# A change to a kernel

A Trainium2 kernel in raw Bass. Each change is traced through the code before it is run; then its result is given, and at the end why.

## The inputs

The reference program's inputs, by name, type and shape:

~~~text
L0_attn_a_h: float32 [8, 512, 128]
L0_attn_a_Wqvk: float32 [128, 384]
L0_attn_a_Wo: float32 [128, 128]
L0_attn_b_Wq: float32 [128, 128]
L0_attn_b_bq: float32 [128]
L0_attn_b_Wdown: float32 [128, 32]
L0_attn_b_bdown: float32 [32]
L0_attn_b_Wup: float32 [32, 256]
L0_attn_b_bup: float32 [256]
L0_attn_b_Wout: float32 [128, 128]
L0_attn_b_bout: float32 [128]
L0_ffn_gate_w: float32 [128, 24]
L0_ffn_gate_b: float32 [24]
L0_ffn_w1: float32 [24, 128, 512]
L0_ffn_b1: float32 [24, 512]
L0_ffn_w2: float32 [24, 512, 128]
L0_ffn_b2: float32 [24, 128]
~~~

## The kernel

This version passes the check below. Parts that the changes do not touch are left out, as marked.

~~~python
import math
from contextlib import ExitStack
import concourse.bass as bass
from concourse import mybir
F32 = mybir.dt.float32
BF16 = mybir.dt.bfloat16
I32 = mybir.dt.int32
ALU = mybir.AluOpType
ACT = mybir.ActivationFunctionType
AX = mybir.AxisListType
P = 128
D = 128
BATCH, SEQ = 8, 512
TILES = BATCH * SEQ // P
TPB = SEQ // P
H, HD = 16, 8
QUADS = H // 4
# ... lines 18 to 23 left out
QS_RING, KT_RING, V_RING = 4, 4, 12
RING = 2 * TPB
EPS = 1e-5
NEG = -1e30
SLOTS = 6
HEADW = 64
HALF = 64
K48 = SLOTS * HD
LATENT = 32
NE, FF = 24, 512
FC = FF // P
GT = 4
TOKENS = TILES * P
REGION = TOKENS + P
DUMMY = NE * REGION
ROW_W = D + 2
STEP = 8
ROW_TILES = STEP * -(-((2 * TOKENS - NE) // P + NE) // STEP)
# ... lines 42 to 44 left out
def hybrid_layer(nc, h, Wqvk, Wo, gate_w, gate_b, w1, w2pack, b1, b2, Wq, bq, Wdown, bdown, Wup, bup, Wout, bout, out):
    ctx = ExitStack()
    with ctx:
        def sb(name, shape, dt=F32):
            return ctx.enter_context(nc.sbuf_tensor(name, shape, dt))
        def ps(name, shape, dt=F32):
            return ctx.enter_context(nc.psum_tensor(name, shape, dt))
        def sem(name):
            return ctx.enter_context(nc.semaphore(name))
        X = sb("X", [P, TILES, D])
        NHALF = sb("NHALF", [P, GT])
        ONE = sb("ONE", [P, 1])
        IDF = sb("IDF", [P, P])
        IDB = sb("IDB", [P, P], BF16)
# ... lines 59 to 63 left out
        WO = sb("WO", [D, D])
# ... lines 65 to 73 left out
        V = sb("V", [P, V_RING, H, HD + 1])
# ... lines 75 to 78 left out
        OS = sb("OS", [P, 2, SEQ])
        RS = sb("RS", [P, 4 * TPB])
        WV = sb("WV", [P, TPB, D])
        WVT = sb("WVT", [D, TPB, P])
        XG = sb("XG", [P, 2, GT, 2, ROW_W])
        XGT = sb("XGT", [D, GT, P])
# ... lines 85 to 89 left out
        GW = sb("GW", [D, NE])
        GB = sb("GB", [P, NE])
        ONER = sb("ONER", [1, P])
        UT = sb("UT", [P, P], BF16)
        ONESB = sb("ONESB", [P, P], BF16)
        STAT = sb("STAT", [P, GT, 6])
        MEAN = sb("MEAN", [P, RING, 2])
        RSD = sb("RSD", [P, RING])
        SHIFT = sb("SHIFT", [P, RING])
        STG = sb("STG", [P, GT, 6])
        MEG = sb("MEG", [P, GT, 2])
        RSG = sb("RSG", [P, GT])
        SHG = sb("SHG", [P, GT])
        RSG1 = sb("RSG1", [P, GT])
# ... lines 104 to 108 left out
        MSK = sb("MSK", [P, GT, NE], BF16)
# ... lines 110 to 122 left out
        ERF = sb("ERF", [ROW_TILES, 2])
        EJ = sb("EJ", [1, ROW_TILES], I32)
        RJ = sb("RJ", [1, ROW_TILES], I32)
# ... lines 126 to 133 left out
        XIT = sb("XIT", [D, 2, P])
# ... lines 135 to 137 left out
        HT = QT[:, :, :, :, :].rearrange("p a g s t -> p (a g s t)").bitcast(F32).rearrange("p (a c t) -> p a c t", a=2, c=FC)
# ... lines 139 to 141 left out
        YC = in_keys.rearrange("p (a k t d) -> p a k t d", a=4, k=2, t=GT)
# ... lines 143 to 146 left out
        f_var = sem("f_var")
        f_pow = sem("f_pow")
        f_rstd = sem("f_rstd")
        r_stat = sem("r_stat")
        r_var = sem("r_var")
        r_g1 = sem("r_g1")
        r_g2 = sem("r_g2")
# ... lines 154 to 159 stand in the diff
        r_xT = sem("r_xT")
        r_xTc = sem("r_xTc")
        r_lg = sem("r_lg")
        r_link = sem("r_link")
        r_mask = sem("r_mask")
# ... lines 165 to 189 left out
        f_yc = [[sem(f"f_yc{ph}{i}") for i in range(2 + 2 * ph)] for ph in range(2)]
        f_ysum = sem("f_ysum")
        f_done = sem("f_done")
# ... lines 193 to 195 left out
        GROUPS = TILES // GT
# ... lines 197 to 205 left out
        LT = sb("LT", [LATENT + 1, 2, P])
        QKR = in_keys[:, 0:16 * D].rearrange("p (a b h d) -> p a b h d", a=RING, b=2, h=H)
        VB = spent_qk[:, 0:8 * D].rearrange("p (a h d) -> p a h d", a=RING, h=H)
        PROD = weights[:, 8 * FF:16 * FF].rearrange("p (a h g d) -> p a h g d", a=2, h=H, g=H)
        ATT = spent_qk[:, 12 * D:16 * D].rearrange("p (a h g) -> p a h g", a=2, h=H)
# ... lines 211 to 217 stand in the diff
        b_w_in = sem("b_w_in")
        b_const = sem("b_const")
        b_xs = sem("b_xs")
        b_xsT = sem("b_xsT")
        b_xst = sem("b_xst")
        b_ql = sem("b_ql")
        b_lat = sem("b_lat")
        b_kv = sem("b_kv")
        b_qk = sem("b_qk")
        b_v = sem("b_v")
        b_prod = sem("b_prod")
        b_att = sem("b_att")
# ... lines 230 to 236 stand in the diff
        b_wvT = sem("b_wvT")
        b_wvt = sem("b_wvt")
        b_o = sem("b_o")
        b_x = sem("b_x")
        banks = [ps(f"bank{i}", [P, SEQ]) for i in range(8)]
# ... lines 242 to 246 left out
            n = math.prod(shape)
            x = psG[:, at:at + n]
            return x if len(shape) == 1 else x.rearrange("p (a b) -> p a b", a=shape[0])
        LG, CAND = choice(0, GT, NE), choice(9 * NE, GT, NE)
        O1H = [FIRST, choice(13 * NE, GT, NE)]
# ... lines 252 to 257 stand in the diff
        const_a = sem("const_a")
        const_ready = sem("const_ready")
        xn_done = sem("xn_done")
        xT_done = sem("xT_done")
        xT_copied = sem("xT_copied")
# ... lines 263 to 296 left out
        def wait(eng, semaphore, n):
            if not isinstance(n, int) or n > 0:
                eng.wait_ge(semaphore, n)
        def exists(T):
            return not isinstance(T, int) or 0 <= T < TILES
        def routed(n):
            return not isinstance(n, int) or 0 <= n < TILES // GT
# ... lines 304 to 343 left out
        def tiles_at(x, T, count=1):
            return x[:, bass.ds(T, count), :]
        def row_at(x, T):
            return x[:, bass.ds(T, 1), :].rearrange("p a d -> p (a d)")
        def group_stats(dve, n, T0, par, i):
            if i == 0:
                wait(dve, f_var, n)
            if i < 2:
                for t in range(2 * i, 2 * i + 2):
                    a = dve.bn_stats(STAT[:, t, :], row_at(X, T0 + t))
# ... lines 354 to 357 left out
            if i >= 2:
                a = dve.bn_aggr(MEAN[:, par * GT + i - 2, :], STAT[:, i - 2, :])
            if i == 5:
                a.then_inc(f_var, 1)
        def deviation(pool, n, stats, rsd, shift, var_done, power_done, done):
            pool.wait_ge(var_done, n + 1)
            pool.tensor_scalar(rsd, stats[:, :, 1], EPS, None, ALU.add).then_inc(power_done, 1)
            pool.tensor_scalar(shift, stats[:, :, 0], -1.0, None, ALU.mult).then_inc(power_done, 1)
            pool.wait_ge(power_done, n * 3 + 2)
            pool.tensor_tensor(rsd, rsd, NHALF[:, :], ALU.pow).then_inc(power_done, 1)
            pool.wait_ge(power_done, n * 3 + 3)
            pool.tensor_tensor(shift, shift, rsd, ALU.mult).then_inc(done, 1)
# ... lines 370 to 375 stand in the diff
            if i < 2:
                for t in range(2 * i, 2 * i + 2):
                    a = dve.bn_stats(STG[:, t, :], row_at(X, T0 + t))
                if i == 1:
                    a.then_inc(r_stat, 1)
            if i == 2:
                dve.wait_ge(r_stat, n + 1)
                wait(dve, r_xg, n)
            if i >= 2:
                a = dve.bn_aggr(MEG[:, i - 2, :], STG[:, i - 2, :])
            if i == 5:
                a.then_inc(r_var, 1)
        def route_deviation(pool, n):
            wait(pool, r_xg, n)
            deviation(pool, n, MEG, RSG[:, :], SHG[:, :], r_var, r_pow, r_rstd)
        def route_normalize(act, n, par, T0, t):
            if t == 0:
                wait(act, r_scat[par], 16 * GT * (n - par))
                act.wait_ge(r_rstd, n + 1)
            a = act.activation(XG[:, par, t, 0, 0:D], row_at(X, T0 + t), ACT.Identity, scale=RSG[:, t:t + 1],
                               bias=SHG[:, t:t + 1])
            if t == GT - 1:
                a.then_inc(r_xg, 1)
        def route_numbers(pool, n, par, T0):
            wait(pool, r_scat[par], 16 * GT * (n - par))
            pool.tensor_copy(XG_I[:, par, :, :, D + 1], tiles_at(DEST, T0, GT)).then_inc(r_number, 1)
        def route_transpose(pe, n, par):
            pe.wait_ge(r_xg, n + 1)
            wait(pe, r_pos, n)
            for t in range(GT):
                mm = pe.transpose(psG[:, t * P:(t + 1) * P], XG[:, par, t, 0, 0:D], IDF[:, :])
            mm.then_inc(r_xT, 1)
        def route_copy(act, n):
            act.wait_ge(r_xT, n + 1)
            act.activation(XGT[:, :, :], psG[:, :].rearrange("p (t c) -> p t c", t=GT), ACT.Copy).then_inc(r_xTc, 1)
        def route_second(act, n, par):
            act.wait_ge(r_xg, n + 1)
            act.activation(XG[:, par, :, 1, 0:D], XG[:, par, :, 0, 0:D], ACT.Copy).then_inc(r_xg2, 1)
        def route_logits(pe, n):
            pe.wait_ge(r_xTc, n + 1)
            for t in range(GT):
                mm = pe.matmul(psG[:, t * NE:(t + 1) * NE], XGT[:, t, :], GW[:, :], start=True, stop=True)
            mm.then_inc(r_lg, 1)
        def linker(dve, done, base):
            count = [0]
            def link(ins):
                count[0] += 1
                ins.then_inc(done, 1)
                dve.wait_ge(done, base + count[0])
# ... lines 425 to 429 left out
        def route_top(dve, n, i):
            k = 0 if i < 7 else 1
            wait(dve, r_link, R_LINKS * n + i)
            if i == 0:
                dve.wait_ge(r_lg, n + 1)
                a = dve.tensor_tensor(LG[:, :, :], psG[:, 0:GT * NE].rearrange("p (t e) -> p t e", e=NE), over_t(GB[:, :]), ALU.add)
            if i in (1, 7):
                a = dve.tensor_reduce(TOP[:, k, :], LG[:, :, :], AX.X, ALU.max)
            if i in (2, 8):
                a = dve.tensor_tensor(CAND[:, :, :], LG[:, :, :], over_e(TOP[:, k, :]), ALU.is_lt)
            if i in (3, 9):
                a = dve.scalar_tensor_tensor(CAND[:, :, :], CAND[:, :, :], float(NE), over_t(IOTA_E[:, :]), ALU.mult, ALU.add)
            if i in (4, 10):
                a = dve.tensor_reduce(IDX[:, :], CAND[:, :, :], AX.X, ALU.min)
            if i in (5, 11):
                a = dve.tensor_tensor(O1H[k][:, :, :], over_t(IOTA_E[:, :]), over_e(IDX[:, :]), ALU.is_equal)
            if i == 6:
                a = dve.scalar_tensor_tensor(LG[:, :, :], O1H[0][:, :, :], NEG, LG[:, :, :], ALU.mult, ALU.add)
            if i == 7:
                a = dve.tensor_reduce(TOP2, LG[:, :, :], AX.X, ALU.max)
            a.then_inc(r_link, 1)
            if i == 8:
                dve.tensor_tensor(TDIF[:, :], TOP2, TOP[:, 0, :], ALU.subtract).then_inc(r_top, 1)
            if i == 11:
                dve.wait_ge(r_link, R_LINKS * n + 12)
                dve.tensor_tensor(MSK[:, :, :], O1H[0][:, :, :], O1H[1][:, :, :], ALU.add).then_inc(r_mask, 1)
        def route_exp(act, n):
            act.wait_ge(r_top, n + 1)
            act.activation(EXPD[:, :], TDIF[:, :], ACT.Exp).then_inc(r_exp, 1)
        def route_ranks(pe, n):
            pe.wait_ge(r_mask, n + 1)
            for t in range(GT + 1):
                out_ = psG[:, (GT + t) * NE:(GT + t + 1) * NE]
                for b in range(t):
                    mm = pe.matmul(out_, ONESB[:, :], MSK[:, b, :], start=(b == 0), stop=(t == GT and b == t - 1))
                if t < GT:
                    mm = pe.matmul(out_, UT[:, :], MSK[:, t, :], start=(t == 0), stop=True)
            mm.then_inc(r_rank, 1)
        def route_rows(dve, n, par, i):
            wait(dve, r_link, R_LINKS * n + 12 + min(i, 3))
            if i == 0:
                dve.wait_ge(r_rank, n + 1)
                ranks = psG[:, GT * NE:2 * GT * NE].rearrange("p (t e) -> p t e", e=NE)
                dve.tensor_tensor(CAND[:, :, :], ranks, over_t(RUN[:, :]), ALU.add)
                dve.tensor_tensor(RANKS[:, :, :], ranks, over_t(RUN[:, :]), ALU.add).then_inc(r_link, 1)
                dve.wait_ge(r_exp, n + 1)
                dve.tensor_scalar(EXP1[:, :], EXPD[:, :], 1.0, None, ALU.add).then_inc(r_g1, 1)
            if i == 1:
                dve.tensor_tensor(RUN[:, :], RUN[:, :], psG[:, 2 * GT * NE:(2 * GT + 1) * NE], ALU.add)
                dve.tensor_tensor(O1H[0][:, :, :], O1H[0][:, :, :], CAND, ALU.mult)
                c = dve.tensor_tensor(O1H[1], O1H[1], RANKS[:, :, :], ALU.mult)
                c.then_inc(r_link, 1)
                dve.wait_ge(r_g1, n + 1)
                dve.reciprocal(XG[:, par, :, 0, D], EXP1[:, :]).then_inc(r_g2, 1)
            if i == 2:
                for k in range(2):
                    c = dve.tensor_reduce(POSF[:, :, k], O1H[k][:, :, :], AX.X, ALU.add)
                c.then_inc(r_link, 1)
                dve.wait_ge(r_g2, n + 1)
# ... lines 489 to 498 stand in the diff
                a = act.activation(row_at(X, T0 + t), row_at(X, T0 + t), ACT.Identity, scale=RSG1[:, t:t + 1], bias=SHG[:, t:t + 1])
            a.then_inc(r_xadd, 1)
        def route_keep(eng, n, par, T0):
            eng.tensor_tensor(tiles_at(X, T0, GT), tiles_at(X, T0, GT), XG[:, par, :, 0, 0:D], ALU.add).then_inc(r_xadd, 1)
        def route_settle(pool, n):
# ... lines 504 to 507 left out
        def route_send(pool, n, par, rows):
            for t, k in rows:
# ... lines 510 to 512 left out
        def expert_tables(dve, ph):
            link = linker(dve, e_link, E_LINKS * ph)
            dve.wait_ge(r_link, R_LINKS * GROUPS * (ph + 1))
            rows = slice(0, ROW_TILES)
            link(dve.tensor_tensor(CE[:, :], RUN[rows, :], RUN0[rows, :], ALU.subtract))
            dve.tensor_copy(PADR[:, :], RUN[0:1, :]).then_inc(e_pad, 1)
            link(dve.tensor_scalar(TI[:, :], CE[:, :], float(P - 1), None, ALU.add))
            link(dve.tensor_scalar(TI[:, :], TI[:, :], 7, None, ALU.arith_shift_right))
            link(dve.tensor_copy(TF[:, :], TI[:, :]))
            link(dve.tensor_tensor_scan(TEND[:, :], ONES_E[:, :], TF[:, :], 0.0, ALU.mult, ALU.add))
            link(dve.tensor_scalar(CMP[:, :], TEND[:, :], IOTA_J[:, :], None, ALU.is_le))
            dve.tensor_scalar(TF[:, :], TF[:, :], -float(P), float(REGION), ALU.mult, ALU.add)
            link(dve.tensor_reduce(ERF[:, 0:1], CMP[:, :], AX.X, ALU.add))
            link(dve.tensor_tensor(CMP[:, :], CMP[:, :], TF[:, :], ALU.mult))
            link(dve.tensor_reduce(ERF[:, 1:2], CMP[:, :], AX.X, ALU.add))
            dve.scalar_tensor_tensor(ERF[:, 1:2], IOTA_J[:, :], float(P), ERF[:, 1:2], ALU.mult, ALU.add).then_inc(e_flat, 1)
# ... lines 529 to 533 left out
        def numbers(eng, name, table, most, count=STEP):
            regs = [eng.alloc_register(f"{name}{u}") for u in range(count)]
            def read(j0):
                eng.load(regs, table[0:1, bass.ds(j0, count)])
                return [eng.snap(r, min_val=0, max_val=most) for r in regs]
            return read
        def over_rows(eng, body, head=None):
# ... lines 541 to 544 left out
            with eng.Fori(1, rounds - 1) as i:
# ... lines 546 to 556 left out
        def sent_before(eng, ph, j, u, back):
            if not (isinstance(j, int) and j < back and ph == 0):
                v = (u - back) % STEP
                eng.wait_ge(f_ys[v], per_buffer(ph, j - back, v, 1))
        def pad_rows(eng, ph, half):
            name = f"end{ph}{half}_"
            ends = numbers(eng, name, PADR, DUMMY - P, NE // 2)
            for r in ends(half * NE // 2):
                eng.dma_start(rows_in[bass.ds(r, P), :], PAD[:, :]).then_inc(e_padded, 16)
        def fetch(eng, ph, g, k):
            buffers = len(f_yc[ph])
            before = ph * GROUPS + max(g + 1 - buffers, 0)
            if before > 0:
                eng.wait_ge(f_done, before)
            eng.dma_start(YC[:, 4 - buffers + g % buffers, k, :, :],
                          rows_out_v[:, k, g * GT:(g + 1) * GT, :]).then_inc(f_yc[ph][g % buffers], 16)
        def experts_sp(sp, ph):
# ... lines 574 to 581 left out
            def load(j, u, first):
                sent_before(sp, ph, j, u, STEP)
                e, r = now["experts"][u], now["rows"][u]
                sp.dma_start(XI[:, u, :], rows_in[bass.ds(r, P), :]).then_inc(f_load[u], 16)
                sp.dma_start(W1[:, u, :], w1[bass.ds(e, 1), :, :].rearrange("a p n -> (a p) n")).then_inc(f_load[u], 16)
            experts, rows = numbers(sp, f"sp_expert{ph}_", EJ, NE - 1), numbers(sp, f"sp_row{ph}_", RJ, DUMMY)
            over_rows(sp, load, lambda j: {"experts": experts(j), "rows": rows(j)})
            def send_group(g):
                sp.wait_ge(f_done, GROUPS + g + 1)
                sp.dma_start(out_v[:, g * GT:(g + 1) * GT, :], X[:, g * GT:(g + 1) * GT, :]).then_inc(out_sent, 16)
# ... lines 592 to 602 left out
        def experts_pool(pool, ph):
            base = ph * ROW_TILES
            def body(j, u, first):
                pool.wait_ge(f_y, base + j + 1)
                wait(pool, e_settled, base + j)
                pool.tensor_tensor(SETTLE[:, 0:1], ONE[:, :], ONE[:, :], ALU.mult).then_inc(e_settled, 1)
# ... lines 609 to 612 left out
        def experts_act(act, ph):
# ... lines 614 to 619 left out
            def gelu(j, u, first):
                e = now["experts"][u]
                act.wait_ge(f_up, base + j + 1)
                for c in range(FC):
                    a = act.activation(HT[:, u % 2, c, :], psH[u % 2][:, c * P:(c + 1) * P], ACT.Gelu,
                                       bias=B1[:, bass.ds(e * FC + c, 1)])
# ... lines 626 to 633 left out
        def experts_pe(pe, ph):
            base = ph * ROW_TILES
            def turn(j, u, first):
                pe.wait_ge(f_load[u], per_buffer(ph, j, u, 2))
                pe.transpose(psXI[u % 2][:, 0:P], XI[:, u, 0:D], IDF[:, :]).then_inc(f_xiT, 1)
            def up(j, u, first):
                pe.wait_ge(f_xit, base + j + 1)
                for c in range(FC):
                    mm = pe.matmul(psH[u % 2][:, c * P:(c + 1) * P], W1[:, u, c * P:(c + 1) * P], XIT[:, u % 2, :],
                                   start=True, stop=True)
                mm.then_inc(f_up, 1)
            def down(j, u, first):
# ... lines 646 to 649 left out
                for c in range(FC):
                    mm = pe.matmul(psY[u % 2][:, 0:D], HT[:, u % 2, c, :],
                                   W2[:, bass.ds(e, 1), c * D:(c + 1) * D].rearrange("p a d -> p (a d)"),
                                   start=(c == 0), stop=(c == FC - 1))
                mm.then_inc(f_down, 1)
# ... lines 655 to 661 left out
            for i in range(2):
                mm = pe.matmul(psG[0:1, i * P:i * P + ROW_TILES], ERF[:, i:i + 1], IDF[0:ROW_TILES, 0:ROW_TILES],
                               start=True, stop=True)
            mm.then_inc(e_turned, 1)
# ... lines 666 to 672 left out
        def combine(eng, ph, g, par):
            n = ph * GROUPS + g
            x = tiles_at(X, GT * g, GT)
            buffers = len(f_yc[ph])
            y = YC[:, 4 - buffers + par]
            wait(eng, f_done, n)
            eng.wait_ge(f_yc[ph][par], (g - par) * (32 // buffers) + 32)
            eng.tensor_tensor(y[:, 0], y[:, 0], y[:, 1], ALU.add).then_inc(f_ysum, 1)
            eng.wait_ge(f_ysum, n + 1)
            eng.tensor_tensor(x, x, y[:, 0], ALU.add).then_inc(f_done, 1)
        def experts_dve(dve, ph):
            base = ph * ROW_TILES
            def xi_copy(j, u, first):
                dve.wait_ge(f_xiT, base + j + 1)
                dve.tensor_copy(XIT[:, u % 2, :], psXI[u % 2][:, 0:P]).then_inc(f_xit, 1)
            def gated(j, u, first):
                e = now["experts"][u]
                dve.wait_ge(f_down, base + j + 1)
                dve.tensor_tensor(YB[:, u % 2, :], psY[u % 2][:, 0:D], B2R[:, bass.ds(e * D, D)], ALU.add).then_inc(f_biased, 1)
                sent_before(dve, ph, j, u, 4)
                dve.wait_ge(f_biased, base + j + 1)
                dve.tensor_scalar(Y[:, u % 4, :], YB[:, u % 2, :], XI[:, u, D:D + 1], None, ALU.mult).then_inc(f_y, 1)
# ... lines 695 to 704 left out
            dve.wait_ge(r_xadd, GROUPS * (ph + 1))
# ... lines 706 to 713 left out
        def attb_pool(pool):
            def products(T, s):
                par, heads = s % 2, H // 4
                q, k = (QKR[:, s, i] for i in range(2))
                pool.wait_ge(b_qk, 2 * (T + 1))
                wait(pool, b_att, T - 1)
                for a in range(0, H, heads):
                    pool.tensor_tensor(PROD[:, par, a:a + heads], q[:, a:a + heads].unsqueeze(2).broadcast_to([P, heads, H, HD]),
                                       k.unsqueeze(1).broadcast_to([P, heads, H, HD]), ALU.mult).then_inc(b_prod, 1)
# ... lines 723 to 745 stand in the diff
                pe.wait_ge(b_xs, T + 1)
                wait(pe, b_v, T - 1)
                pe.transpose(psP[s % 2][:, 0:P], XS[:, s % 2, :], IDF[:, :]).then_inc(b_xsT, 1)
            def queries(T, s):
                ps_ = psP[s % 2]
# ... lines 751 to 757 left out
            def turn_out(T, s):
                pe.wait_ge(b_wv, T + 1)
                wait(pe, b_x, T)
                pe.transpose(psF[:, 0:P], BWV[:, s % 2, :], IDF[:, :]).then_inc(b_wvT, 1)
            def project_out(T, s):
                pe.wait_ge(b_wvt, T + 1)
                pe.matmul(psF[:, 0:D], BWVT[:, s % 2, :], BO_W[:, :], start=True, stop=False)
                pe.matmul(psF[:, 0:D], ONER[:, :], BO_B[:, :], start=False, stop=True).then_inc(b_o, 1)
            def total(T, s, half):
                if half == 0:
                    pe.wait_ge(b_p2, T + 1)
                    wait(pe, b_wv, T - 1)
                for v in range(half * H // 2, (half + 1) * H // 2):
# ... lines 771 to 776 stand in the diff
                if exists(T - 1):
                    total(T - 1, (s - 1) % RING, 0)
                if exists(T + 3):
                    turn_in(T + 3, (s + 3) % RING)
                if exists(T - 2):
                    turn_out(T - 2, (s - 2) % RING)
                if s % GT == 1 and routed(g - 2):
# ... lines 784 to 786 left out
                if exists(T + 3):
                    queries(T + 3, (s + 3) % RING)
                if exists(T - 1):
                    total(T - 1, (s - 1) % RING, 1)
                if exists(T + 3):
# ... lines 792 to 797 stand in the diff
                act.wait_ge(b_xsT, T + 1)
                act.activation(XST[:, s % 2, :], psP[s % 2][:, 0:P], ACT.Copy).then_inc(b_xst, 1)
            def latents(T, s):
                act.wait_ge(b_ql, T + 1)
                act.activation(LT[0:LATENT, s % 2, :], psP[s % 2][0:LATENT, D:D + P], ACT.Identity, bias=BD_B[:, :]).then_inc(b_lat, 1)
            def copies(T, s):
                ps_ = psP[s % 2]
                kv = ps_[:, 2 * D:4 * D].rearrange("p (h c) -> p h c", h=H)
                act.wait_ge(b_kv, T + 1)
                wait(act, b_prod, 4 * (T - 7))
                act.activation(QKR[:, s, 0], ps_[:, 0:D].rearrange("p (h c) -> p h c", h=H), ACT.Copy, scale=float(HD) ** -0.5).then_inc(b_qk, 1)
                act.activation(QKR[:, s, 1], kv[:, :, 0:HD], ACT.Copy).then_inc(b_qk, 1)
                wait(act, b_p2, T - 7)
                act.activation(VB[:, s], kv[:, :, HD:2 * HD], ACT.Copy).then_inc(b_v, 1)
            def normalize(T, s, g):
                if s % GT == 0:
                    act.wait_ge(f_rstd, GROUPS + g + 1)
                act.activation(XS[:, s % 2, :], row_at(X, T), ACT.Identity, scale=RSD[:, s:s + 1],
# ... lines 816 to 826 stand in the diff
                if s % GT == 2 and routed(g - 2):
                    keep_scaled(act, GROUPS + g - 2, GT * (g - 2))
                if exists(T):
                    exps(T, s)
                if exists(T + 2):
# ... lines 832 to 834 left out
                if exists(T - 2):
                    act.wait_ge(b_wvT, T - 1)
                    act.activation(BWVT[:, s % 2, :], psF[:, 0:P], ACT.Copy).then_inc(b_wvt, 1)
                if s % GT == 1 and routed(g - 2):
                    route_copy(act, GROUPS + g - 2)
                if exists(T + 3):
                    latents(T + 3, (s + 3) % RING)
                if exists(T + 4):
                    normalize(T + 4, (s + 4) % RING, g + 1)
                if s % GT == 0 and routed(g - 2):
                    for t in range(GT):
# ... lines 846 to 851 stand in the diff
            def tile_at(x, T):
                return x[:, bass.ds(T, 1), :].rearrange("p a d -> p (a d)")
            def slot(T, s, g):
                V = (s - 1) % RING
                if exists(T):
# ... lines 857 to 864 stand in the diff
                if exists(T - 3):
                    dve.wait_ge(b_o, T - 2)
# ... lines 867 to 882 stand in the diff
                    wait(dve, b_wvT, T - 3)
                    dve.tensor_tensor(BWV[:, s % 2, :].rearrange("p (h d) -> p h d", h=H),
                                      psS[s % 2][:, 0:D].rearrange("p (h d) -> p h d", h=H),
                                      ARS[:, s % 2, :].unsqueeze(2).broadcast_to([P, H, HD]), ALU.mult).then_inc(b_wv, 1)
                if s % GT == 0 and routed(g - 3):
                    for i in range(4):
                        route_rows(dve, GROUPS + g - 3, (g - 3) % 2, i)
                if s % GT == 1 and 1 <= g + 2 < GROUPS:
# ... lines 891 to 905 stand in the diff
            combine(dve, 0, 0, 0)
# ... lines 907 to 912 stand in the diff
        def _(sp):
            for b in range(BATCH):
                sp.dma_start(X[:, b * TPB:(b + 1) * TPB, :], h_v[:, b * TPB:(b + 1) * TPB, :]).then_inc(x_in[b], 16)
            sp.dma_start(WQ[:, :], Wqvk).then_inc(w_in, 16)
            sp.dma_start(WO[:, :], Wo).then_inc(w_in, 16)
# ... lines 918 to 927 left out
        def split_parts(pool, u):
            q, k = (QK[:, u // QUADS % 2, i, u % QUADS].rearrange("p t (h d) -> p (t h) d", d=HD) for i in range(2))
            qs, ks = (m[:, :, 0:K48].rearrange("p h (c d) -> p h c d", c=SLOTS) for m in (QS[:, u % QS_RING], KS[:, u % 2]))
            rq, rk = (R1[:, i, :].rearrange("p (h d) -> p h d", h=H) for i in range(2))
            def spread(x, n):
                return x.unsqueeze(2).broadcast_to([P, H, n, HD])
            def ones(n):
                return ONE[:, :].unsqueeze(2).unsqueeze(3).broadcast_to([P, H, n, HD])
# ... lines 936 to 938 left out
            pool.tensor_tensor(qs[:, :, 0:3, :], spread(q, 3), ones(3), ALU.mult).then_inc(hi_done, 1)
            pool.tensor_tensor(ks[:, :, 2:5, :], spread(k, 3), ones(3), ALU.mult).then_inc(hi_done, 1)
# ... lines 941 to 944 left out
            pool.tensor_tensor(qs[:, :, 3:6:2, :], spread(rq, 2), ones(2), ALU.mult).then_inc(mid_done, 1)
            pool.tensor_tensor(ks[:, :, 0:6:5, :], spread(rk, 2), ones(2), ALU.mult).then_inc(mid_done, 1)
# ... lines 947 to 949 left out
        def normalize(pool, T):
            r = T % RING
            if T % GT == 0:
                pool.wait_ge(f_rstd, T // GT + 1)
            wait(pool, xT_done, T)
            pool.tensor_scalar(XN[:, :], row_at(X, T), MEAN[:, r, 0:1], RSD[:, r:r + 1], ALU.subtract,
                               ALU.mult).then_inc(xn_done, 1)
        @block.gpsimd
        def _(pool):
            pool.memset(NHALF[:, :], -0.5).then_inc(const_a, 1)
            pool.memset(ONE[:, :], 1.0).then_inc(const_a, 1)
            pool.memset(IDF[:, :], 0.0).then_inc(const_a, 1)
# ... lines 962 to 970 left out
            for m in (IDF, IDB):
# ... lines 972 to 978 left out
            halves = (slice(0, HALF), slice(HALF, P))
            pool.wait_ge(const_ready, count[0])
            for rows in halves:
                mark(RA[rows, :], HALF, ALU.is_ge, NEG, 0, -1, 1)
                mark(RB[rows, :], HALF, ALU.is_ge, NEG, 0, 1, -1)
                for half in range(2):
                    mark(LA[rows, half, :], P, ALU.not_equal, 1.0, HALF * half, -1, 1)
                    mark(LB[rows, half, :], P, ALU.not_equal, 1.0, HALF * half, -1, 1)
# ... lines 987 to 992 left out
            for rows in halves:
                mark(RA[rows, :], HALF, ALU.not_equal, NEG, 1 - HALF, 0, 1)
                mark(LA[rows, 1, 0:HALF], HALF, ALU.not_equal, 1.0, 1 - HALF, 0, 1)
                mark(RB[rows, :], HALF, ALU.not_equal, NEG, 0, 0, 1)
                mark(LB[rows, 0, HALF:P], HALF, ALU.not_equal, 1.0, 0, 0, 1)
            pool.wait_ge(const_ready, count[0])
            ffn_consts_pool(pool)
            for u in range(-AHEAD - 1, UNITS + 10):
                if unit(u + SPLIT_AHEAD):
                    split_parts(pool, u + SPLIT_AHEAD)
                for g in range(GROUPS):
                    if u == 4 * g + 7:
                        route_deviation(pool, g)
                    if u == max(4 * g - 8, -AHEAD - 1):
                        group_deviation(pool, g, g % 2)
                if exists(u + AHEAD + 1):
                    normalize(pool, u + AHEAD + 1)
                for g in range(GROUPS):
                    if u == 4 * g + 8:
                        route_numbers(pool, g, g % 2, GT * g)
# ... lines 1013 to 1022 left out
        def _(pe):
            def rows_of(j):
                return slice(HEADW * (j % 2), HEADW * (j % 2) + HEADW)
            def x_transpose(T):
# ... lines 1027 to 1031 left out
                pe.transpose(psM[:, 0:P], XN[:, :], IDF[:, :]).then_inc(xT_done, 1)
# ... lines 1033 to 1035 left out
            def transposes(src, done):
                for g in range(2):
                    for t in range(TPB):
                        mm = pe.transpose(psT[:, g, t, :], src[:, 4 * t + 2 * g:4 * t + 2 * g + 2, :], IDB[:, :])
                mm.then_inc(done, 1)
# ... lines 1041 to 1052 left out
            def mask(diagonals, rows, left, right, m, done):
                for half in range(2):
                    mm = pe.matmul(diagonals[:, :, HALF * half:HALF * half + HALF], left[rows, half, :],
                                   right[rows, :].unsqueeze(1).broadcast_to([HALF, m, HALF]), start=False,
                                   stop=(half == 1), skip_group_check=True)
                mm.then_inc(done, 1)
            def scoresA(n, u, k):
# ... lines 1060 to 1069 left out
                for i, (j, t, at) in enumerate(parts):
                    rows = slice(HEADW * (j % 2), HEADW * (j % 2) + K48)
                    pe.matmul(bank[:, at:at + (t + 1) * P], QT[rows, u % 2, j // 2, t, :],
                              KT[rows, u % KT_RING, j // 2, 0:t + 1, :], start=(i == 0), stop=False, skip_group_check=True)
                mask(diagonals, rows_of(k), LA, RA, diagonals.shape[1], scoresA_done)
            def scoresB(m, u, k):
# ... lines 1076 to 1085 left out
                for i, (j, t, at) in enumerate(parts):
                    rows = slice(HEADW * (j % 2), HEADW * (j % 2) + K48 + 2)
                    pe.matmul(bank[:, at:at + (TPB - t) * P], KT[rows, u % KT_RING, j // 2, t, :],
                              QT2[rows, u % 2, j // 2, t:TPB, :], start=(i == 0), stop=False, skip_group_check=True)
                mask(diagonals, rows_of(k), LB, RB, diagonals.shape[1], scoresB_done)
            def pv(u, piece):
# ... lines 1092 to 1096 left out
                for t, q0, q1 in (((0, 0, 256),), ((0, 256, 512),), ((1, 128, 512),), ((3, 384, 512), (2, 256, 512)))[piece]:
                    for j in range(4):
# ... lines 1099 to 1106 left out
                        mm = pe.matmul(psO[32 * j:32 * j + HD + 1, q0:q1], V[:, (T0 + t) % V_RING, 4 * (u % QUADS) + j, :], p_,
                                       start=(piece == 0), stop=(t == 2), skip_group_check=True)
                if piece == 3:
                    mm.then_inc(pv_done, 1)
            def o_transposes(u):
# ... lines 1112 to 1115 left out
                for t in range(TPB):
                    mm = pe.transpose(psM[:, t * P:(t + 1) * P], OS[:, u % 2, t * P:(t + 1) * P], IDF[:, :])
                mm.then_inc(oT_done, 1)
            def wv_transposes(b):
                pe.wait_ge(wv_done, QUADS * (b + 1))
                for t in range(TPB):
                    mm = pe.transpose(psM[:, t * P:(t + 1) * P], WV[:, t, :], IDF[:, :])
                mm.then_inc(wvT_done, 1)
            def out_project(b):
                pe.wait_ge(wvT_copied, b + 1)
                for t in range(TPB):
                    mm = pe.matmul(psM[:, t * P:(t + 1) * P], WVT[:, t, :], WO[:, :], start=True, stop=True)
                mm.then_inc(wo_done, 1)
# ... lines 1129 to 1169 left out
            pe.wait_ge(b_x, TILES)
            experts_pe(pe, 1)
        @block.scalar
        def _(act):
            def xT_copy(T):
                act.wait_ge(xT_done, T + 1)
                act.activation(XT[:, :], psM[:, 0:P], ACT.Copy).then_inc(xT_copied, 1)
            def qkv_copy(T):
# ... lines 1178 to 1180 left out
                act.activation(QK[:, b % 2, :, :, T % TPB, :],
                               psM[:, :].rearrange("p (i q c) -> p i q c", i=4, q=QUADS)[:, 0:3:2], ACT.Copy).then_inc(qk_copied, 1)
                act.activation(V[:, T % V_RING, :, 0:HD], psM[:, D:2 * D].rearrange("p (h d) -> p h d", h=H),
                               ACT.Copy).then_inc(v_copied, 1)
            def qT_copy(u):
                act.wait_ge(qT_done, u + 1)
                act.activation(QT[:, u % 2], psT, ACT.Copy).then_inc(qT_copied, 1)
            def kT_copy(u):
                act.wait_ge(kT_done, u + 1)
                act.activation(KT[:, u % KT_RING], psT, ACT.Copy).then_inc(kT_copied, 1)
            def exps(m, u, k):
# ... lines 1192 to 1194 left out
                act.activation(PT[:, m % PT_SLOTS, :], psB[m % 2][:, :], ACT.Exp, scale=float(D) ** -0.5).then_inc(exp_done, 1)
            def o_copy(u):
                act.wait_ge(pv_done, u + 1)
                wait(act, oT_done, u - 1)
                act.activation(OS[:, u % 2, :], psO[:, :], ACT.Copy).then_inc(o_copied, 1)
            def wvT_copy(b):
                act.wait_ge(wvT_done, b + 1)
                act.activation(WVT[:, :, :], psM[:, :].rearrange("p (t c) -> p t c", t=TPB), ACT.Copy).then_inc(wvT_copied, 1)
# ... lines 1203 to 1232 left out
        def _(dve):
# ... lines 1234 to 1236 left out
            def maxes(n, u, k):
                bank, par = psA[n % 2], u % 2
                dve.wait_ge(scoresA_done, n + 1)
                if k < 4:
                    a = dve.tensor_reduce(NM[:, par, 3, k:k + 1], bank[:, :], AX.X, ALU.max, negate=True)
                elif k < 8:
                    a = dve.tensor_reduce(PX[:, par, k - 4, :], bank[:, :].rearrange("p (m t) -> p m t", m=4), AX.X, ALU.max)
                else:
                    a = dve.tensor_reduce(NM[:, par, 1, k - 8:4:2], bank[:, :].rearrange("p (m t) -> p m t", m=2), AX.X, ALU.max,
                                          negate=True)
                a.then_inc(max_done, 1)
            def m_parts(u):
# ... lines 1249 to 1251 left out
                dve.tensor_reduce(NM[:, par, 2, :], PX[:, par, :, 0:3], AX.X, ALU.max, negate=True)
                dve.tensor_reduce(NM[:, par, 0, :], PX[:, par, :, 3:4], AX.X, ALU.max, negate=True).then_inc(nm_done, 1)
                dve.wait_ge(nm_done, u + 1)
                dve.wait_ge(qT_done, u + 1)
                dve.tensor_reduce(qs[:, :, K48], m.unsqueeze(2), AX.X, ALU.max).then_inc(m_hi_done, 1)
                dve.wait_ge(m_hi_done, 2 * u + 1)
                dve.tensor_reduce(NMH[:, par].rearrange("p t h -> p (t h)"), qs[:, :, K48:K48 + 1], AX.X, ALU.max,
                                  negate=True).then_inc(m_hi_done, 1)
                dve.wait_ge(m_hi_done, 2 * u + 2)
                with nc.allow_low_precision(reason="the rest of the maximum behind its first bf16 part"):
                    dve.tensor_reduce(qs[:, :, K48 + 1], NMP[:, par].rearrange("p i t h -> p (t h) i"), AX.X,
                                      ALU.add).then_inc(m_done, 1)
            def weigh(u):
# ... lines 1265 to 1268 left out
                dve.reciprocal(rs, o[:, :, :, HD]).then_inc(rs_done, 1)
# ... lines 1270 to 1272 left out
                dve.tensor_tensor(WV[:, :, 32 * q:32 * q + 32].rearrange("p t (j d) -> p t j d", j=4), o[:, :, :, 0:HD],
                                  rs.unsqueeze(3).broadcast_to([P, TPB, 4, HD]), ALU.mult).then_inc(wv_done, 1)
            def add_attention(b):
                dve.wait_ge(wo_done, b + 1)
                dve.tensor_tensor(tiles_at(X, TPB * b, TPB), tiles_at(X, TPB * b, TPB),
                                  psM[:, :].rearrange("p (t c) -> p t c", t=TPB), ALU.add).then_inc(x1_done, 1)
            def slot(n, u, k):
# ... lines 1280 to 1289 left out
                for g in range(2, GROUPS):
                    j = n - STEPS * (4 * g - 9)
                    if j in LN_J:
                        if j == 2:
                            dve.wait_ge(x_in[g], 16)
                        if j == 5:
                            dve.wait_ge(f_rstd, g - 1)
                            dve.wait_ge(xn_done, GT * (g - 1))
                        group_stats(dve, g, GT * g, g % 2, LN_J[j])
                for g, j in routes(n):
                    if j in STATS_J:
                        if j == 5:
                            dve.wait_ge(x1_done, g + 1)
                        route_stats(dve, g, GT * g, STATS_J[j])
                    if j in TOP_J:
                        route_top(dve, g, TOP_J[j])
# ... lines 1306 to 1308 left out
            dve.memset(V[:, :, :, HD], 1.0).then_inc(const_v, 1)
# ... lines 1310 to 1325 left out
            for g in range(GROUPS):
                combine(dve, 1, g, g % len(f_yc[1]))
_OUTS = [((BATCH, SEQ, D), 'float32')]
def kernel(**inputs):
# ... lines 1330 to 1359 left out
    for i, (shape, dtype) in enumerate(_OUTS):
# ... lines 1361 to 1365 left out
~~~

## The check

Each version is built for the chip and then run in the instruction-level simulator with its race detector on. The run must end, and the outputs must be finite and agree with the reference within bounds. A version can fail by a data race, a semaphore race, a deadlock, NaN or inf, wrong values, a read of memory that it has not written, or a refusal by the build. The simulator fills memory that was never written with NaN and refuses most reads of bytes that still belong to an earlier tile.

## Change 1, to the kernel above

~~~diff
--- before.py
+++ after.py
@@ -154,6 +154,10 @@
         r_pow = sem("r_pow")
         r_rstd = sem("r_rstd")
         r_more = sem("r_more")
+        f_eps = sem("f_eps")
+        r_eps = sem("r_eps")
+        bf_pow = sem("bf_pow")
+        br_pow = sem("br_pow")
         r_xg = sem("r_xg")
         r_xg2 = sem("r_xg2")
         r_xadd = sem("r_xadd")
@@ -211,7 +215,7 @@
         AMX = sb("AMX", [P, 2, H])
         spent_qs = QS[:, :, :, :].rearrange("p r t c -> p (r t c)").bitcast(F32)
         PROD2 = [x.rearrange("p (g h d) -> p g h d", g=H, h=H) for x in (weights[:, 16 * FF:20 * FF], spent_qs)]
-        ASUM = sb("ASUM", [P, H])
+        ASUM = sb("ASUM", [P, 2, H])
         ARS = sb("ARS", [P, 2, H])
         BWV = spent_o[:, 4 * D:6 * D].rearrange("p (a d) -> p a d", a=2)
         BWVT = spent_o[:, 6 * D:8 * D].rearrange("p (a t) -> p a t", a=2)
@@ -230,7 +234,6 @@
         b_max = sem("b_max")
         b_ex = sem("b_ex")
         b_p2 = sem("b_p2")
-        b_red2 = sem("b_red2")
         b_sum = sem("b_sum")
         b_rs = sem("b_rs")
         b_wv = sem("b_wv")
@@ -252,6 +255,7 @@
         TOP2, IDX, POSF = choice(17 * NE, GT), choice(GT * NE, GT), choice(GT * NE, GT, 2)
         psXI, psH, psY = banks[0:2], banks[2:4], banks[4:6]
         psP, psF, psS = banks[0:2], banks[2], banks[4:6]
+        psY2 = [x[:, 2 * D:4 * D].rearrange("p (t d) -> p t d", t=2) for x in psS]
         EX = [banks[i][:, 0:H * H].rearrange("p (h g) -> p h g", h=H) for i in (3, 6)]
         x_in = [sem(f"x_in{b}") for b in range(BATCH)]
         w_in = sem("w_in")
@@ -370,6 +374,21 @@
         def group_deviation(pool, n, par):
             group = slice(par * GT, (par + 1) * GT)
             deviation(pool, n, MEAN[:, group, :], RSD[:, group], SHIFT[:, group], f_var, f_pow, f_rstd)
+        def add_eps(dve, n, stats, var_done, done):
+            dve.wait_ge(var_done, n + 1)
+            dve.tensor_scalar(stats[:, :, 0], stats[:, :, 0], -1.0, None, ALU.mult)
+            dve.tensor_scalar(stats[:, :, 1], stats[:, :, 1], EPS, None, ALU.add).then_inc(done, 1)
+        def power(pool, n, stats, rsd, shift, eps_done, power_done, done):
+            pool.wait_ge(eps_done, n - GROUPS + 1)
+            pool.tensor_tensor(rsd, stats[:, :, 1], NHALF[:, :], ALU.pow).then_inc(power_done, 1)
+            pool.wait_ge(power_done, n - GROUPS + 1)
+            pool.tensor_tensor(shift, stats[:, :, 0], rsd, ALU.mult).then_inc(done, 1)
+        def group_power(pool, n, par):
+            group = slice(par * GT, (par + 1) * GT)
+            power(pool, n, MEAN[:, group, :], RSD[:, group], SHIFT[:, group], f_eps, bf_pow, f_rstd)
+        def route_power(pool, n):
+            wait(pool, r_xg, n)
+            power(pool, n, MEG, RSG[:, :], SHG[:, :], r_eps, br_pow, r_rstd)
         def route_stats(dve, n, T0, i):
             if i == 0:
                 wait(dve, r_var, n)
@@ -489,10 +508,10 @@
                 dve.tensor_tensor(XG[:, par, :, 1, D], EXPD[:, :], XG[:, par, :, 0, D], ALU.mult).then_inc(r_gate, 1)
             if i == 3:
                 dve.tensor_copy(POS[:, par, :, :], POSF[:, :, :]).then_inc(r_pos, 1)
-        def keep_more(pool, n):
-            wait(pool, r_xadd, n)
-            pool.wait_ge(r_rstd, n + 1)
-            pool.tensor_scalar(RSG1[:, :], RSG[:, :], 1.0, None, ALU.add).then_inc(r_more, 1)
+        def keep_more(dve, n):
+            wait(dve, r_xadd, n)
+            dve.wait_ge(r_rstd, n + 1)
+            dve.tensor_scalar(RSG1[:, :], RSG[:, :], 1.0, None, ALU.add).then_inc(r_more, 1)
         def keep_scaled(act, n, T0):
             act.wait_ge(r_more, n - GROUPS + 1)
             for t in range(GT):
@@ -723,23 +742,18 @@
             def slot(T, s, g):
                 if exists(T + 1):
                     products(T + 1, (s + 1) % RING)
-                if s % GT == 0:
-                    if 1 <= g + 1 < GROUPS:
-                        group_deviation(pool, GROUPS + g + 1, (g + 1) % 2)
-                    if routed(g - 2):
-                        route_numbers(pool, GROUPS + g - 2, g % 2, GT * (g - 2))
-                    if 2 <= g + 2 < GROUPS:
-                        combine(pool, 0, g + 2, g % 2)
+                if s % GT == 0 and 1 <= g + 1 < GROUPS:
+                    group_power(pool, GROUPS + g + 1, (g + 1) % 2)
+                if s % GT == 3 and routed(g - 1):
+                    route_power(pool, GROUPS + g - 1)
+                if s % GT == 0 and routed(g - 2):
+                    route_numbers(pool, GROUPS + g - 2, g % 2, GT * (g - 2))
                 if s % GT == 1 and routed(g - 3):
                     route_settle(pool, GROUPS + g - 3)
-                if s % GT == 3 and routed(g - 1):
-                    wait(pool, r_xadd, GROUPS + g - 1)
-                    route_deviation(pool, GROUPS + g - 1)
-                    keep_more(pool, GROUPS + g - 1)
                 if s % GT > 0 and routed(g - 3):
                     rows = (((0, 0), (0, 1), (1, 0)), ((1, 1), (2, 0), (2, 1)), ((3, 0), (3, 1)))[s % GT - 1]
                     route_send(pool, GROUPS + g - 3, (g - 3) % 2, rows)
-            group_deviation(pool, GROUPS, 0)
+            group_power(pool, GROUPS, 0)
             over_eights(slot)
         def attb_pe(pe):
             def turn_in(T, s):
@@ -771,6 +785,15 @@
                     mm = pe.matmul(psS[s % 2][:, 0:D], IDF[:, :], PROD2[s % 2][:, v, :, :], start=(v == 0), stop=(v == H - 1))
                 if half == 1:
                     mm.then_inc(b_sum, 1)
+            def gather(m):
+                y = YC[:, 2 + m % 2]
+                pe.wait_ge(f_yc[0][m % 2], (m - m % 2) * 16 + 32)
+                pe.wait_ge(f_done, m)
+                for a in range(2):
+                    t = slice(2 * a, 2 * a + 2)
+                    for i, rows in enumerate((y[:, 0, t], y[:, 1, t], tiles_at(X, GT * m + 2 * a, 2))):
+                        mm = pe.matmul(psY2[a], IDF[:, :], rows, start=(i == 0), stop=(i == 2))
+                mm.then_inc(f_ysum, 1)
             def slot(T, s, g):
                 if s % GT == 0 and routed(g - 3):
                     route_ranks(pe, GROUPS + g - 3)
@@ -792,6 +815,8 @@
                     keys(T + 3, (s + 3) % RING)
                 if s % GT == 1 and routed(g - 2):
                     route_logits(pe, GROUPS + g - 2)
+                if s % GT == 3 and 2 <= g + 3 < GROUPS:
+                    gather(g + 3)
             over_eights(slot)
         def attb_act(act):
             def turned_in(T, s):
@@ -816,11 +841,17 @@
                                bias=SHIFT[:, s:s + 1]).then_inc(b_xs, 1)
             def exps(T, s):
                 act.wait_ge(b_max, T + 1)
-                wait(act, b_red2, T - 1)
+                wait(act, b_rs, T - 1)
                 wait(act, b_p2, T - 1)
                 for h in range(H):
-                    a = act.activation(EX[s % 2][:, h, :], ATT[:, s % 2, h, :], ACT.Exp, bias=AMX[:, s % 2, h:h + 1])
+                    a = act.activation(EX[s % 2][:, h, :], ATT[:, s % 2, h, :], ACT.Exp, bias=AMX[:, s % 2, h:h + 1],
+                                       accum_out=ASUM[:, s % 2, h:h + 1])
                 a.then_inc(b_ex, 1)
+            def gathered(m):
+                act.wait_ge(f_ysum, m + 1)
+                for a in range(2):
+                    c = act.activation(tiles_at(X, GT * m + 2 * a, 2), psY2[a], ACT.Copy)
+                c.then_inc(f_done, 1)
             def slot(T, s, g):
                 if s % GT == 0 and routed(g - 3):
                     route_exp(act, GROUPS + g - 3)
@@ -846,6 +877,8 @@
                         route_normalize(act, GROUPS + g - 2, g % 2, GT * (g - 2), t)
                 if s % GT == 1 and routed(g - 2):
                     route_second(act, GROUPS + g - 2, g % 2)
+                if s % GT == 0 and 2 <= g + 2 < GROUPS:
+                    gathered(g + 2)
             normalize(0, 0, 0)
             over_eights(slot)
         def attb_dve(dve):
@@ -857,8 +890,6 @@
                     dve.wait_ge(b_prod, 4 * (T + 1))
                     wait(dve, b_ex, T - 1)
                     dve.tensor_reduce(ATT[:, s % 2], PROD[:, s % 2], AX.X, ALU.add).then_inc(b_att, 1)
-                if s % GT == 2 and routed(g - 2):
-                    route_top(dve, GROUPS + g - 2, 0)
                 if exists(T):
                     dve.wait_ge(b_att, T + 1)
                     dve.tensor_reduce(AMX[:, s % 2, :], ATT[:, s % 2], AX.X, ALU.max, negate=True).then_inc(b_max, 1)
@@ -867,16 +898,12 @@
                     dve.tensor_tensor(tile_at(X, T - 3), tile_at(X, T - 3), psF[:, 0:D], ALU.add).then_inc(b_x, 1)
                 if exists(T - 1):
                     dve.wait_ge(b_ex, T)
-                    dve.tensor_reduce(ASUM[:, :], EX[V % 2], AX.X, ALU.add).then_inc(b_red2, 1)
                     wait(dve, b_sum, T - 2)
                     dve.tensor_tensor(PROD2[V % 2],
                                       EX[V % 2].rearrange("p h g -> p g h").unsqueeze(3).broadcast_to([P, H, H, HD]),
                                       VB[:, V].unsqueeze(2).broadcast_to([P, H, H, HD]), ALU.mult).then_inc(b_p2, 1)
-                    dve.wait_ge(b_red2, T)
                     wait(dve, b_wv, T - 2)
-                    dve.reciprocal(ARS[:, V % 2, :], ASUM[:, :]).then_inc(b_rs, 1)
-                if s % GT == 2 and routed(g - 2):
-                    route_top(dve, GROUPS + g - 2, 1)
+                    dve.reciprocal(ARS[:, V % 2, :], ASUM[:, V % 2, :]).then_inc(b_rs, 1)
                 if exists(T - 2):
                     dve.wait_ge(b_sum, T - 1)
                     dve.wait_ge(b_rs, T - 1)
@@ -891,15 +918,23 @@
                     if g + 2 == 1:
                         combine(dve, 0, 1, 1)
                     dve.wait_ge(f_done, g + 3)
+                    dve.wait_ge(b_xs, max(GT * (g + 1), 0))
                     for i in range(6):
                         group_stats(dve, GROUPS + g + 2, GT * (g + 2), g % 2, i)
+                    add_eps(dve, GROUPS + g + 2, MEAN[:, g % 2 * GT:g % 2 * GT + GT, :], f_var, f_eps)
+                if s % GT == 1 and routed(g - 1):
+                    dve.wait_ge(b_x, GT * (g - 1) + 2)
+                    route_stats(dve, GROUPS + g - 1, GT * (g - 1), 0)
                 if s % GT == 2 and routed(g - 2):
-                    for i in range(2, 6):
+                    for i in range(6):
                         route_top(dve, GROUPS + g - 2, i)
                 if s % GT == 2 and routed(g - 1):
                     dve.wait_ge(b_x, GT * g)
-                    for i in range(6):
+                    for i in range(1, 6):
                         route_stats(dve, GROUPS + g - 1, GT * (g - 1), i)
+                    add_eps(dve, GROUPS + g - 1, MEG, r_var, r_eps)
+                if s % GT == 0 and routed(g - 2):
+                    keep_more(dve, GROUPS + g - 2)
                 if s % GT == 3 and routed(g - 2):
                     for i in range(6, 12):
                         route_top(dve, GROUPS + g - 2, i)
@@ -907,6 +942,7 @@
             dve.wait_ge(f_done, 1)
             for i in range(6):
                 group_stats(dve, GROUPS, 0, 0, i)
+            add_eps(dve, GROUPS, MEAN[:, 0:GT, :], f_var, f_eps)
             over_eights(slot)
             dve.wait_ge(b_x, TILES)
         @block.sync
~~~

### Trace

Step 1. The diff, hunk by hunk.
- Adds semaphores f_eps, r_eps, bf_pow, br_pow.
- ASUM becomes [P, 2, H], 64 more bytes per partition; b_red2 goes.
- psY2 is a new view: columns 256 to 511 of banks 4 and 5 (psS).
- add_eps (DVE), power, group_power and route_power (Pool) replace deviation in the second layer; they touch MEAN, MEG, RSD, SHIFT, RSG, SHG.
- keep_more moves from Pool to DVE.
- Pool slot: combine, keep_more and `wait(pool, r_xadd, GROUPS + g - 1)` go.
- PE gets gather(m): reads YC and X, writes psY2, increments f_ysum.
- ACT: exps writes ASUM through accum_out and waits on b_rs; gathered(m) copies psY2 into X and increments f_done.
- DVE: the ASUM reduction goes, route_top is regrouped, part 0 of route_stats moves to s % 4 == 1, add_eps and keep_more are added, and a b_xs wait is added.

Step 2. Does the ASUM rotation hold? exps(T) writes ASUM[:, s % 2] after `wait(act, b_rs, T - 1)`. For T = 5, b_rs >= 4 says that tiles 0 to 3 have their reciprocals, and tile 3 is the last user of slot 1. The reader does `dve.wait_ge(b_ex, T)` first. EX of tile 3 is covered by b_p2 >= 4. The b_red2 increment and both of its waits go together. This closes.

Step 3. Do the add_eps counts agree? group_stats(n = 8) raises f_var to 9, add_eps waits for 9, and f_eps becomes 1; power waits for n - GROUPS + 1 = 1, and bf_pow runs 1, 2, and so on. MEAN[:, :, 0] holds the negated mean, so shift = -mean * rsd, as before. The rewrite of MEAN for group g + 2 waits on b_xs >= 4(g + 1), meaning that group g was normalized after its f_rstd. MEG is guarded by r_xg n in route_stats part 2. ACT raises that b_xs in slot 4g - 1, ahead of DVE slot 4g + 1, so no cycle appears.

Step 4. Does the early part 0 of route_stats read finished rows? At slot 4g + 1 it waits for b_x >= 4g - 2, tiles up to 4g - 3, and it reads tiles 4g - 4 and 4g - 3. STG's former use is covered by r_var n. This closes.

Step 5. Do the gather counts agree? For m = 2 (g = -1, s % 4 == 3): f_yc[0][0] >= 2 * 16 + 32 = 64, the second use of that buffer at two DMAs each. f_done >= 2 comes from combine 0 and combine 1. f_ysum is 2 after those combines, gather makes it 3, and gathered waits for 3. f_done then becomes 3, and DVE at g = 0 waits for g + 3 = 3. For m = 7 (g = 4): f_yc[0][1] >= 128, f_done >= 7. No deadlock shows. The operands are legal: identity and SBUF rows into PSUM, 256 fp32 columns per matmul.

Step 6. Does gather's start=True break an open sum? In a PE slot, total(T-1, 0) and total(T-1, 1) both come before gather at the end of the slot, so no psS group is open. Later totals begin with start=True, and by then both gather sums are complete. Clearing the written bits leaves the data alone. Values survive as far as accumulation goes.

Step 7. Is anything else using banks 4 and 5 during gather? Take m = 3 at T = 3. PE issues total(2), which writes bank 4 columns 0 to 127, and its last matmul raises b_sum to 3. gather(3) then writes bank 4 columns 256 to 511 and bank 5 columns 256 to 511. It waits only on `f_yc[0][m % 2]` and `f_done`.

DVE in slot 4 handles tile 2: `dve.wait_ge(b_sum, T - 1)` is b_sum >= 3, and it then reads `psS[s % 2][:, 0:D]`, which is bank 4, all partitions. Its other waits, b_rs and b_wvT, involve nothing after gather. So the DVE read and the gather write to bank 4 have no order. Tile 1's read of bank 5, in DVE slot 3, is also uncovered: total(2) waits for b_wv >= 1, which covers tile 0 only.

The columns are disjoint, but the Trainium skill's PSUM page says that TensorE writing while another engine reads the same bank and quadrant is a collision even at disjoint columns, and that hardware does not arbitrate. psY2 shares banks with psS, so this is a conflict.

Step 8. Does the ACT side have the same trouble? gathered(3) runs at the end of ACT slot 4 and reads bank 4, then bank 5. PE in slot 4 issues total(3), which writes bank 5 columns 0 to 127 after b_p2 >= 4 and b_wv >= 2. Those follow exps(3) in ACT slot 3, not gathered. No wait on f_done stands before total. In DVE slot 4 the tile 2 read of bank 4 may also meet ACT's read of bank 4; that page counts two readers as a collision too. This second family of conflicts recurs for m = 3 to 7.

Step 9. Was the removed r_xadd wait needed? keep_scaled(n-1) on ACT in slot 4g + 2 reads SHG as its bias. route_power(n) on Pool in slot 4g + 3 rewrites SHG, waiting on r_xg n (raised in ACT slot 4g) and r_eps (DVE slot 4g + 2). In the middle, products(T+1) waits on b_qk, which may come after keep_scaled on ACT; the line that places copies in the slot is left out.

At g = 7, T = 31, products(32) does not exist. DVE slot 30 waits on b_ex 30 (ACT slot 29), b_o 28 (through ACT slot 29) and r_lg (through ACT slot 29), none of them after keep_scaled in ACT slot 30. So the SHG write and that read have no order in the tail: a second race, at g = 7 and again at g = 8.

Step 10. keep_more on DVE reads RSG in slot 4g after r_rstd, and the next RSG write follows the later r_eps; RSG1 is guarded by r_xadd n. This closes.

Step 11. Weighing. Counts, shapes and arithmetic agree, so wrong values or a hang are not expected first. Met first are the bank conflicts on banks 4 and 5 around gather(3), with no ordering wait on any schedule; the SHG race in the tail comes later. The forecast is a data race, most likely the PSUM bank conflict between gather or gathered and the psS traffic.

Verdict before the run: it fails with a data race (chance of passing: 10 in 100).

### Result

The version failed with a data race.

~~~text
PsumBankConflict: PSUM bank conflict (core 0): PE WRITE(bank4) and the earlier Activation READ(bank4) both use PSUM bank 4, partitions 0-31, and nothing orders them: the earlier instruction is Activation instruction #980 and engine PE is only synchronized with Activation instructions through #978.
Prior Instruction I-13799 : ACT Activation wait:S[f_ysum]>=3 out=[dt.float32@X_set+1024:[[4096, 128], [1, 256]]] in=[dt.float32@bank4_set+256:[[512, 128], [1, 256]], 0, 1, 0] func=ActivationFunctionType.Copy 
Current Instruction I-9467 :  PE Matmult wait:S[b_p2]>=1 out=[dt.float32@bank4_set:[[512, 128], [1, 128]]] in=[dt.float32@PT_set+8192:[[10240, 128], [1, 128]], dt.float32@IDF_set:[[128, 128], [1, 128]]] start_tensor_calc=True stop_tensor_calc=False tile_size=(128, 128) tile_position=(0, 0) 
~~~

## Trying a fix

Step 8 found this family. `S[f_ysum]>=3` marks Activation #980 as `gathered(2)` reading bank4; `S[b_p2]>=1` marks the PE write as `total(0, 0)`. PE knows Activation only through #978. The repair must also cover step 7's unordered DVE reads and step 9's SHG race.

~~~diff
--- before.py
+++ after.py
@@ -389,4 +389,5 @@
         def route_power(pool, n):
             wait(pool, r_xg, n)
+            wait(pool, r_xadd, n)
             power(pool, n, MEG, RSG[:, :], SHG[:, :], r_eps, br_pow, r_rstd)
         def route_stats(dve, n, T0, i):
@@ -790,4 +791,5 @@
                 pe.wait_ge(f_yc[0][m % 2], (m - m % 2) * 16 + 32)
                 pe.wait_ge(f_done, m)
+                wait(pe, b_wv, GT * m - 9)
                 for a in range(2):
                     t = slice(2 * a, 2 * a + 2)
@@ -798,4 +800,6 @@
                 if s % GT == 0 and routed(g - 3):
                     route_ranks(pe, GROUPS + g - 3)
+                if s % GT == 0 and 2 <= g + 2 < GROUPS:
+                    pe.wait_ge(f_done, g + 3)
                 if exists(T - 1):
                     total(T - 1, (s - 1) % RING, 0)
@@ -854,4 +858,6 @@
                 c.then_inc(f_done, 1)
             def slot(T, s, g):
+                if s % GT == 0 and 2 <= g + 2 < GROUPS:
+                    gathered(g + 2)
                 if s % GT == 0 and routed(g - 3):
                     route_exp(act, GROUPS + g - 3)
@@ -878,6 +884,4 @@
                 if s % GT == 1 and routed(g - 2):
                     route_second(act, GROUPS + g - 2, g % 2)
-                if s % GT == 0 and 2 <= g + 2 < GROUPS:
-                    gathered(g + 2)
             normalize(0, 0, 0)
             over_eights(slot)
~~~

`gather(m)` follows every earlier psS read through `b_wv`; the next `total` follows `gathered(m)` through `f_done`. Moving `gathered` to the head of the ACT slot avoids a cycle through `b_wvT`. The `r_xadd` wait orders the SHG rewrite. The main risk is a deadlock through left-out lines: `project_out(T - 2)` likely stands in PE slot T, before `gather`, and `copies(T + 2)` in ACT slot T. A further hidden race is possible, but success is more likely. Chance of passing: 77 in 100.

The patched version passed the check.

The pass confirms that the kernel's slot order, left-out lines included, admits the new waits without a deadlock; the patched version was not run on a chip. The patch cures the fault and gives up overlap: `gather` no longer runs beside the DVE's weighing of the preceding tile, nor the next `total` beside `gathered`. The `r_xadd` hunk restores one removed wait and was not tested alone. The forecast's slots for `project_out` and `copies` were guesses at left-out lines.

## Why change 1 failed

The deciding rule is the PSUM page's of the Trainium skill: a TensorE write and a ScalarE read in one bank and quadrant at the same time collide, even on disjoint columns. Before the change these sums had only DVE readers, and `wait(pe, b_wv, T - 1)` guarded the reuse of each bank.

A run on the chip would go wrong if the two overlap: that page says colliding reads mostly return wrong data and the run ends with status 1004.

The trace in hindsight. The forecast was right. Step 8 decided it: ACT's read of psY2 against a later `total` with no `f_done` wait.

Step 8's range in "recurs for m = 3 to 7" is too short: the family starts at m = 2, the reported pair. Step 8 is false in "the tile 2 read of bank 4 may also meet ACT's read of bank 4": before `gathered(3)`, ACT slot 4 waits for b_wvT >= 3, and `turn_out(2)`, which raises it, waits for b_wv >= 3, so that DVE read is over. Step 11 is false in "Met first are the bank conflicts on banks 4 and 5 around gather(3)": `gathered(2)` in bank 4 is met first.

Step 7's gather against the DVE read of tile 2 in bank 4 stands by the code but was not reported; the patched version orders it with `wait(pe, b_wv, GT * m - 9)`, which is b_wv >= 3 for m = 3. Step 7 is false in "Tile 1's read of bank 5, in DVE slot 3, is also uncovered": `turn_out(1)` in PE slot 3 comes before the gather and waits for b_wv >= 2, which covers tile 1.

Step 9's SHG race was not reported. Up to g = 7 it turns on the left-out placement of `copies`; at g = 8, where no `products` call is left, it does not. The patched version closes it with `wait(pool, r_xadd, n)`.

To carry over. When a new PSUM view shares a bank with an existing accumulator, check that any two accesses of different engines to the same bank and quadrant are ordered: the new writes against earlier reads, and later accesses against the new reader. Start at the first trip, where `wait` with n <= 0 emits nothing.
